# A change to a kernel

A Trainium2 kernel in raw Bass. Each change is traced through the code before it is run; then its result is given, and at the end why.

## The inputs

From the reference program:

~~~python
kernel_name = 'mk_adaln_d1_jaxref_r4_22f9aa'
~~~

The reference program's inputs, by name, type and shape:

~~~text
L0_attn_x: float32 [2, 1024, 512]
L0_attn_Wq: float32 [512, 512]
L0_attn_Wk: float32 [32, 512]
L0_attn_Wv: float32 [32, 512]
L0_attn_Wo: float32 [512, 512]
L0_attn_w_pre: float32 [512]
L0_attn_w_qn: float32 [32]
L0_attn_w_kn: float32 [32]
L0_ffn_router_weight: float32 [64, 512]
L0_ffn_e_bias: float32 [64]
L0_ffn_w_gate: float32 [64, 512, 176]
L0_ffn_w_up: float32 [64, 512, 176]
L0_ffn_w_down: float32 [64, 176, 512]
L0_ffn_sh_gate: float32 [512, 176]
L0_ffn_sh_up: float32 [512, 176]
L0_ffn_sh_down: float32 [176, 512]
L0_c: float32 [2, 512]
L0_wmod: float32 [512, 3072]
~~~

## The kernel

This version passes the check below. Parts that the changes do not touch are left out, as marked.

~~~python
import concourse.bass as bass
from concourse import mybir
from contextlib import ExitStack
B, S, D = 2, 1024, 512
H, HD = 16, 32
P = 128
NTOK = B * S
TPB = S // P
NT = NTOK // P
KC = D // P
GH = 4
NG = H // GH
E, EI, TOPK, GROUPS, TOPG = 64, 176, 8, 8, 4
CAP = 2 * 1024 * TOPK // E
HALVES = CAP // P
# ... lines 16 to 19 left out
IA = 112
IB = EI - IA
# ... lines 22 to 28 left out
CW = 256
CT = CW // P
CPB = S // CW
NCHUNK = NTOK // CW
QK = 3 * HD + 2
# ... lines 34 to 41 stand in the diff
C_COS = P
C_SIN = C_COS + TPB * HD
C_EROW = C_SIN + TPB * HD
# ... lines 45 to 47 left out
def build_program(nc, x, c_t, wmod, wq_t, wkv_t, wo_t, w_pre, w_qn, w_kn, router_t, e_bias,
# ... lines 49 to 56 left out
    ctx = ExitStack()
    with ctx:
        def sem(name):
            return ctx.enter_context(nc.semaphore(name))
        def sb(where, name, shape, dt=f32):
            return where.enter_context(nc.sbuf_tensor(name, shape, dt))
        xres = sb(ctx, "xres", [P, NT, D])
        con = sb(ctx, "con", [P, NCONST])
        mods = sb(ctx, "mods", [P, 3, B, D])
        mcol = sb(ctx, "mcol", [P, 2, KC, B])
        ident_b = sb(ctx, "ident_b", [P, P], bf16)
        bias_b = sb(ctx, "bias_b", [P, P], bf16)
        upper_b = sb(ctx, "upper_b", [P, P], bf16)
        ones_b = sb(ctx, "ones_b", [P, P], bf16)
        ones = sb(ctx, "ones", [P, HD])
        mhalf = sb(ctx, "mhalf", [P, NT + 1])
        tokid = sb(ctx, "tokid", [P, NT], i32)
        ebias = sb(ctx, "ebias", [P, E])
        wkq = sb(ctx, "wkq", [P, HD])
        rw = sb(ctx, "rw", [P, KC, E])
        wo = sb(ctx, "wo", [P, KC, D])
# ... lines 78 to 98 stand in the diff
        ct_s = sb(pre, "ct_s", [P, KC, B])
        gate_t = sb(pre, "gate_t", [B, D])
# ... lines 101 to 106 left out
        silu_c = sb(pre, "silu_c", [P, KC, B])
        st = sb(pre, "st", [P, NT, 6])
# ... lines 109 to 114 stand in the diff
        score = sb(att, "score", [P, RT, E])
        biased = sb(att, "biased", [P, RT, E])
        hi4 = sb(att, "hi4", [P, RG, 4])
        lo4 = sb(att, "lo4", [P, RG, 4])
        hi2 = sb(att, "hi2", [P, RG, 2])
# ... lines 120 to 143 left out
        v_sb = sb(att, "v_sb", [P, B, TPB, HD])
        sums_s = sb(att, "sums_s", [P, 2, CW])
        scratch = sb(att, "scratch", [P, D])
        st2 = sb(att, "st2", [P, 2, 6])
        mv2 = sb(att, "mv2", [P, 2, 2])
        ve2 = sb(att, "ve2", [P, 2])
        rstd2 = sb(att, "rstd2", [P, 2])
# ... lines 151 to 154 left out
        rr = sb(att, "rr", [P, H + 1])
# ... lines 156 to 194 left out
        ps = ctx.enter_context(nc.psum_tensor("ps", [P, 8, 512], f32))
        def pair(n):
            return ps[:, 2 * n:2 * n + 2, :]
        ga, sbias, cscale = (mods[:, n, :, :] for n in range(3))
        ident = con[:, C_ID:C_ID + P]
# ... lines 200 to 204 left out
        s_mod_in = sem("s_mod_in")
        s_rows_in = [sem(f"s_rows_in{k}") for k in range(2)]
        s_small = sem("s_small")
        s_x = [sem(f"s_x{b}") for b in range(B)]
        s_slot_init = sem("s_slot_init")
        s_init = sem("s_init")
        s_weights = sem("s_weights")
        s_h2_out = [sem(f"s_h2_out{p}") for p in range(2)]
        s_wts, s_wts_out = sem("s_wts"), sem("s_wts_out")
        s_slot = sem("s_slot")
        s_slots_in = sem("s_slots_in")
        s_sh_w = sem("s_sh_w")
        s_wu = [sem(f"s_wu{p}") for p in range(2)]
        s_wd = [sem(f"s_wd{p}") for p in range(2)]
        s_xg = [sem(f"s_xg{r}") for r in range(RING)]
        s_eg = [sem(f"s_eg{r}") for r in range(RING)]
        s_added = [sem(f"s_added{p}") for p in range(2)]
        s_acc_a = [sem(f"s_acc_a{c}") for c in range(NF)]
        s_acc_b = [sem(f"s_acc_b{c}") for c in range(NF)]
        s_out = sem("s_out")
        s_silu, s_mod, s_modv, s_ready = (sem(n) for n in ("s_silu", "s_mod", "s_modv", "s_ready"))
        s_zero = sem("s_zero")
        s_rows, s_rows_out, s_gates = sem("s_rows"), sem("s_rows_out"), sem("s_gates")
        (s_var, s_rstd, s_xn, s_xT, s_hT, s_q, s_qk, s_square, s_rope, s_ms, s_rr, s_parts, s_pack, s_packT, s_mm,
         s_max, s_nmax, s_st, s_qT) = (sem("s_" + n) for n in (
# ... lines 230 to 235 stand in the diff
         s_pay) = (sem("s_" + n) for n in (
             "oss", "oms", "orstd", "at", "atd", "var2", "rstd2", "h2", "h2t", "h2T", "lg", "ex", "sel", "pos",
             "pay"))
        s_T, s_xa, s_xd, s_gu, s_act, s_hidden, s_hh, s_hid, s_dn, s_ya, s_yd = (sem("s_e" + n) for n in (
            "T", "xa", "xd", "gu", "act", "hidden", "hh", "hid", "dn", "ya", "yd"))
        s_guh, s_gul, s_dh, s_dl, s_shh, s_shl = (sem("s_" + n) for n in (
            "guh", "gul", "dh", "dl", "shh", "shl"))
        s_fin = sem("s_fin")
        s_yfree = sem("s_yfree")
        s_step = sem("s_step")
        def hold(eng, semaphore, value):
            eng.wait_ge(semaphore, value)
            eng.sem_inc(s_step, 1)
        def accumulator(e):
            return e % 2 if e < E - SERIAL else 1
        def adds_before(e, a):
            return sum(accumulator(k) == a for k in range(e))
        def xtile(t):
            return xres[:, t, :]
# ... lines 255 to 270 stand in the diff
        def keys(q):
            return CT * (q % CPB + 1)
        def steps_before(q):
            return sum(NG * keys(k) for k in range(q))
        def steps_at(m, lag=0):
            found = []
            for q in range(NCHUNK):
                start = (CT * q + CT) * H + OFFSET + lag
                for n in range(NG * keys(q)):
                    if start + n * CT * H // (NG * keys(q)) == m:
                        found.append((q, n // keys(q), n % keys(q)))
            return found
        def step_of(q, g, kt):
# ... lines 284 to 289 stand in the diff
            return ps[:, S_BANK + n % 2, :].rearrange("p (a k) -> p a k", a=2)
        SLOTTED = 16 * RT * TOPK
        ROUTE_AT = [(RT * r + 8) * H + 6 for r in range(NR)]
        FILL_AT = [(RT * r + 9) * H + 8 for r in range(NR)]
        block = ctx.enter_context(nc.Block())
        @block.sync
        def _(sp):
# ... lines 297 to 300 left out
            def load_x(c):
                sp.dma_start(xres[:, XT * c:XT * c + XT, :], xv[:, XT * c:XT * c + XT, :])\
                  .then_inc(s_x[c * XT // TPB], 16)
            for c in range(TPB // XT):
# ... lines 305 to 315 left out
            for b in range(B):
                sp.dma_start(mods[:, :, b, :], rows_dram[b, 0:3 * D].rearrange("(n d) -> n d", d=D).unsqueeze(0)
                             .to_broadcast([P, 3, D])).then_inc(s_gates, 16)
# ... lines 319 to 324 left out
            sp.dma_start(h2_dram[NTOK:NTOK + EXTRA, :].rearrange("(t p) n -> p t n", p=P),
                         zeros[:, 0:D + E].unsqueeze(1).to_broadcast([P, EXTRA // P, D + E])).then_inc(s_init, 16)
            for p in range(2):
                sp.dma_start(acc_dram[p].rearrange("(t p) n -> p t n", p=P),
                             zeros[:, 0:D].unsqueeze(1).to_broadcast([P, (NTOK + EXTRA) // P, D])).then_inc(s_init, 16)
            for t in range(NT):
                sp.wait_ge(s_h2, t + 1)
# ... lines 332 to 349 left out
            for n in range(NSH):
                if n == RING:
                    sp.wait_ge(s_pay, NR)
                    for b in range(B):
                        sp.dma_start(gb[:, b, :], rows_dram[b, 3 * D:4 * D].unsqueeze(0).to_broadcast([P, D])).then_inc(s_gb, 16)
# ... lines 355 to 378 left out
        def _(pool):
            def inv_sqrt(dst, src, n):
                return pool.tensor_tensor(dst, src, mhalf[:, 0:n], ALU.pow)
# ... lines 382 to 387 left out
                    in_=pay[:, ii:ii + 1], in_offset=None).then_inc(s_slot, 16)
            pool.memset(h2[:, :, :], 0.0).then_inc(s_zero, 1)
# ... lines 390 to 400 stand in the diff
                inv_sqrt(rstd2[:, slot:slot + 1], ve2[:, slot:slot + 1], 1).then_inc(s_rstd2, 1)
            def causal(q, g, kt):
                n = step_of(q, g, kt)
                pool.wait_ge(s_exp, 2 * n + 2)
                at = first_query(q, kt)
                tile = probs[:, n % PROBS, :, at:at + P]
                pool.affine_select(out=tile, in_=tile, compare_op=ALU.is_ge, fill=0.0, base=0,
                                   pattern=[[0, GH], [1, P]], channel_multiplier=-1).then_inc(s_mask, 1)
            def row_rms(q):
                pool.wait_ge(s_oms, q + 1)
                inv_sqrt(orstd[:, q % 2, :], oms[:, :], CT).then_inc(s_orstd, 1)
            for t in range(FIRST, LAST + 1):
                a, odd = t - 4 - t % 2, t % 2
                for h in range(H):
# ... lines 415 to 420 stand in the diff
                        head_rms(t + 1)
                    if h == 13 and not odd and 0 <= a < NT:
                        row_rms(a // CT)
# ... lines 424 to 438 left out
            def gather(e):
                r = (e + NSH) % RING
                pool.wait_ge(s_xd, e + NSH - RING + 1)
                for h in range(HALVES):
                    at = e * HALVES + h
                    pool.indirect_dma_start(
                        out=xg[r][:, h, :], out_offset=None, in_=h2_dram,
                        in_offset=bass.IndirectOffsetOnAxis(ap=slots[:, at:at + 1], axis=0)).then_inc(s_eg[r], 16)
            def add_rows(e):
# ... lines 448 to 450 left out
                pool.sem_inc(s_yfree, 1)
# ... lines 452 to 455 left out
                for h in range(HALVES):
                    at = e * HALVES + h
                    pool.indirect_dma_start(
                        out=acc_dram[a], out_offset=bass.IndirectOffsetOnAxis(ap=slots[:, at:at + 1], axis=0),
                        in_=y[e % 2][:, h, :], in_offset=None, compute_op=ALU.add).then_inc(s_added[a], 16)
# ... lines 461 to 467 left out
        def _(act):
# ... lines 469 to 472 left out
            act.dma_start(ebias[:, :], e_bias.unsqueeze(0).to_broadcast([P, E])).then_inc(s_small, 16)
            act.dma_start(wqn_s[:, :], w_qn.unsqueeze(0).to_broadcast([P, HD])).then_inc(s_small, 16)
            act.dma_start(wkn_s[:, :], w_kn.unsqueeze(0).to_broadcast([P, HD])).then_inc(s_small, 16)
            act.dma_start(wq[:, :, :], wq_t).then_inc(s_weights, 16)
            act.dma_start(wkv[:, :, :], wkv_t).then_inc(s_weights, 16)
            act.dma_start(wo[:, :, :], wo_t).then_inc(s_weights, 16)
            act.dma_start(rw[:, :, :], router_t).then_inc(s_weights, 16)
            act.wait_ge(s_mod_in, 32)
            act.activation(silu_c[:, :, :], ct_s[:, :, :], ACT.Silu).then_inc(s_silu, 1)
# ... lines 482 to 491 stand in the diff
                b, i = divmod(t, TPB)
                if t:
                    act.wait_ge(s_rope, t)
                act.wait_ge(s_kv, t + 1)
                act.activation(qk[:, H, :], ps[:, X_BANK, 0:HD], ACT.Copy)
                act.activation(v_sb[:, b, i, :], ps[:, X_BANK, HD:2 * HD], ACT.Copy).then_inc(s_kve, 1)
            def query_out(t):
# ... lines 499 to 504 stand in the diff
                act.activation(sq[:, :, :], qk[:, :, :], ACT.Square).then_inc(s_square, 1)
            def pack_out(t):
                b, i = divmod(t, TPB)
                act.wait_ge(s_pack, t + 1)
                if t >= 2:
                    act.wait_ge(s_mm, pieces_before(t - 1))
                act.activation(qpT[:, t % 2, :, :], ps[:, Y_BANK, :].rearrange("p (g t) -> p g t", t=P), ACT.Copy)
                act.activation(kT[0:QK, b, i * P:i * P + P], ps[0:QK, X_BANK, 0:P], ACT.Copy)
            def keys_out(t):
                i = t % TPB
                if t and i == 0:
# ... lines 516 to 522 stand in the diff
                if q4 == 0 and t == CT:
                    act.wait_ge(s_rows_out, 16)
                if q4 == 0 and q >= 2:
                    act.wait_ge(s_sc, 2 * steps_before(q - 1))
                act.wait_ge(s_st, t * NG + q4 + 1)
                at = t % CT * P
                act.activation(qT[q % 2][0:QK, GH * q4:GH * q4 + GH, at:at + P],
                               ps[0:QK, X_BANK + q4 % 2, :].rearrange("p (g t) -> p g t", t=P), ACT.Copy).then_inc(s_qT, 1)
            def exponentials(q, g, kt):
                n, off = step_of(q, g, kt), first_query(q, kt)
# ... lines 533 to 551 stand in the diff
                act.wait_ge(s_h2t, t + 1)
                act.activation(h2T[:, :, :], ps[:, Z_BANK, :].rearrange("p (c t) -> p c t", t=P), ACT.Copy)\
                   .then_inc(s_h2T, 1)
            def logits_out(t):
                if t >= RT:
                    act.wait_ge(s_exr, t // RT)
# ... lines 558 to 563 stand in the diff
                    for q, g, kt in steps_at(t * H + h):
                        exponentials(q, g, kt)
                    for q, g, kt in steps_at(t * H + h, LAG):
                        if kt == keys(q) - 1:
                            copy_out(q, g)
                    if 2 <= h < 2 + NG and 0 <= t - 1 < NT:
                        stack_out(t - 1, h - 2)
                    if 0 <= t + 2 < NT:
                        if h == 8:
                            key_value_out(t + 2)
                        if h == 10:
# ... lines 575 to 580 stand in the diff
                        if h == 14:
                            pack_out(t + 1)
# ... lines 583 to 595 left out
            def rows_hi(n, p):
                hold(act, s_gu, n + 1)
                act.wait_ge(s_T, n + 3)
                act.activation(x_hi[p][:, :, :].rearrange(flat), pair(0).rearrange(flat), ACT.Copy).then_inc(s_xa, 1)
# ... lines 600 to 642 left out
            def weighted(e, p):
                hold(act, s_yfree, e + 1)
                hold(act, s_dn, e + NSH + 3)
                act.activation(y[p][:, 0, :], ps[:, 6, :], ACT.Copy,
                               scale=weight[:, ds(e * HALVES, 1)]).then_inc(s_ya, 1)
# ... lines 648 to 664 left out
        def _(pe):
            pe.wait_ge(s_silu, 1)
            for m in range(2):
                for cc in range(KC):
                    for k in range(KC):
                        col = (m * KC + cc) * B
                        last = pe.matmul(ps[:, 0, col:col + B], wmod_a[:, k, m * D + cc * P:m * D + (cc + 1) * P],
# ... lines 672 to 676 left out
            def turn_x(t):
                pe.wait_ge(s_xn, t + 1)
# ... lines 679 to 685 stand in the diff
                    pe.wait_ge(s_hT, t + 1)
                    if t >= 2:
# ... lines 688 to 701 stand in the diff
                pe.wait_ge(s_parts, t + 1)
                pe.wait_ge(s_hT, min(t + 3, NT))
                pe.wait_ge(s_kve, min(t + 2, NT))
                pe.wait_ge(s_qk, min(t + 2, NT))
# ... lines 706 to 715 stand in the diff
                for n, first, heads, lo, hi in pieces_at(i, h):
                    if n == 0:
                        pe.wait_ge(s_packT, t + 1)
# ... lines 719 to 736 stand in the diff
                for j in range(GH):
                    last = pe.transpose(ps[0:QK, X_BANK + q4 % 2, j * P:(j + 1) * P], qs[:, t % 2, GH * q4 + j, :], ident)
                last.then_inc(s_st, 1)
            def scores(q, g, kt):
                b, off, n = q // CPB, first_query(q, kt), step_of(q, g, kt)
                if g == 0 and kt == 0:
                    pe.wait_ge(s_qT, CT * (q + 1) * NG)
                for pr in range(2):
                    if 2 * n + pr >= 2:
                        pe.wait_ge(s_exp, 2 * n + pr - 1)
# ... lines 747 to 766 stand in the diff
                    pe.wait_ge(s_ex, CT * q)
                for j in range(CT):
                    for g in range(NG):
                        rows_q = oT[:, q % 2, g, j * P:(j + 1) * P]
                        last = pe.matmul(ps[:, Z_BANK, j * P:(j + 1) * P], rows_q, rows_q, start=(g == 0),
                                         stop=(g == NG - 1))
                last.then_inc(s_oss, 1)
            def out_project(t, half):
                q, j = divmod(t, CT)
# ... lines 776 to 779 left out
                for g in (2 * half, 2 * half + 1):
                    last = pe.matmul(ps[:, Z_BANK, :], oT[:, q % 2, g, j * P:(j + 1) * P], wo[:, g, :], start=(g == 0),
                                     stop=(g == NG - 1))
                if half:
                    last.then_inc(s_at, 1)
            def turn(t):
                pe.wait_ge(s_h2, t + 1)
# ... lines 787 to 796 left out
            def count(r):
# ... lines 798 to 802 left out
                for i in range(RT):
                    dst = ps[:, Z_BANK, i * E:(i + 1) * E]
                    pe.matmul(dst, ones_b[:, :], seen_b[:, :], start=True, stop=False)
                    for before in range(i):
                        pe.matmul(dst, ones_b[:, :], sel_b[:, before, :], start=False, stop=False)
# ... lines 808 to 816 left out
            for t in range(FIRST, LAST + 1):
                a, odd = t - 4 - t % 2, t % 2
                for h in range(H):
                    if 0 <= t < NT:
                        row_max(t, h)
# ... lines 822 to 828 stand in the diff
                        stack(t - 1, h - 2)
                    if 0 <= t + 2 < NT:
# ... lines 831 to 859 left out
            pe.sem_inc(s_T, 2)
            pe.sem_inc(s_gu, 2)
            pe.sem_inc(s_dn, 2)
# ... lines 863 to 871 left out
            def up(n, p, w_hi, w_lo):
                pe.wait_ge(s_hidden, n + 1)
                pe.wait_ge(s_xa, n + 1)
                both = (ps[:, 4 + p, 0:CAP], IA, 2 * IB)
# ... lines 876 to 941 left out
        def _(dve):
            dve.memset(kpad[:, :, :].bitcast(f32), 0.0)
            dve.memset(ones[:, :], 1.0)
# ... lines 945 to 948 left out
            def statistics(b):
                dve.wait_ge(s_x[b], 16 * (TPB // XT))
                for t in range(b * TPB, (b + 1) * TPB):
                    dve.bn_stats(st[:, t, :], xres[:, t, :])
                dve.drain()
                for t in range(b * TPB, (b + 1) * TPB):
# ... lines 955 to 960 stand in the diff
            dve.tensor_copy(ident_b[:, :], ident)
            dve.tensor_copy(bias_b[:, :], mask_s[:, 0:P])
            dve.tensor_copy(upper_b[:, :], mask_s[:, P:2 * P])
            dve.drain()
            dve.memset(ks[:, 3 * HD:QK], 1.0)
            dve.scalar_tensor_tensor(wkq[:, :], wqn_s[:, :], float(HD) ** -0.5, wkn_s[:, :], ALU.mult, ALU.mult)
            dve.drain()
            dve.sem_inc(s_ready, 1)
# ... lines 969 to 971 left out
            dve.tensor_scalar(mcol[:, 1, :, :], cols[:, 1, :, :], 1.0, None, ALU.add).then_inc(s_modv, 1)
            def modulation_row(n):
# ... lines 974 to 977 left out
                elif n == 2:
                    dve.tensor_scalar(dst, src, 1.0, None, ALU.add)
                else:
                    dve.drain()
                    dve.tensor_scalar(gate_t[:, :], src, 0.0, 0.5, ALU.is_ge, ALU.subtract)
                    dve.drain()
                    dve.scalar_tensor_tensor(gate_a[:, :], gate_t[:, :], 2.0, src, ALU.mult, ALU.mult)
                    dve.drain()
                    dve.tensor_scalar(gate_a[:, :], gate_a[:, :], 0.25, 2.0, ALU.max, ALU.mult)
                    dve.drain()
                    dve.tensor_tensor(dst, gate_t[:, :], gate_a[:, :], ALU.mult)
# ... lines 989 to 1001 stand in the diff
                shape = [P, H + 1, half]
                if n == 0:
                    dve.drain()
                    dve.wait_ge(s_kve, t + 1)
                    dve.wait_ge(s_qk, t + 1)
# ... lines 1007 to 1012 stand in the diff
                                      sin[:, i, half:HD].unsqueeze(1).to_broadcast(shape), ALU.mult)
                elif n == 2:
                    dve.wait_ge(s_square, t + 1)
                    dve.reduce_sum(ssq[:, :], sq[:, :, :], AX.X).then_inc(s_rope, 1)
                    dve.drain()
# ... lines 1018 to 1044 stand in the diff
                    dve.tensor_tensor(ks[:, HD:2 * HD].bitcast(f32r), t1[:, H, :], ks[:, 0:HD], ALU.subtract)\
                       .then_inc(s_parts, 1)
            def row_max(t, h):
                i = t % TPB
                for n, first, heads, lo, hi in pieces_at(i, h):
                    n += pieces_before(t)
                    dve.wait_ge(s_mm, n + 1)
                    dve.tensor_reduce(nmax[:, 1 if lo else 0, first:first + heads], max_view(n, heads, hi - lo), AX.X, ALU.max,
                                      negate=True).then_inc(s_max, 1)
            def end_max(t):
                q_parts = qs[:, t % 2, :, :]
                dve.drain()
                if t % TPB >= 4:
                    dve.tensor_tensor(nmax[:, 0, :], nmax[:, 0, :], nmax[:, 1, :], ALU.min)
                    dve.drain()
                dve.tensor_copy(q_parts[:, :, 3 * HD].bitcast(f32r), nmax[:, 0, :])
                dve.drain()
# ... lines 1062 to 1077 stand in the diff
                for j in range(CT):
                    dve.tensor_tensor_reduce(scratch[:, j * P:(j + 1) * P], ps[:, Z_BANK, j * P:(j + 1) * P], ident, 1.0, 0.0,
                                             ALU.mult, ALU.add, oms[:, j:j + 1])
                dve.drain()
                dve.tensor_scalar(oms[:, :], oms[:, :], 1.0 / D, RMS_EPS, ALU.mult, ALU.add).then_inc(s_oms, 1)
            def residual(t, n):
                q, j = divmod(t, CT)
                slot, xt = t % 2, xtile(t)
                dve.drain()
                if n == 0:
# ... lines 1088 to 1091 left out
                    dve.scalar_tensor_tensor(scratch[:, :], ps[:, Z_BANK, :], orstd[:, q % 2, j:j + 1], ga[:, t // TPB, :],
                                             ALU.mult, ALU.mult).then_inc(s_atd, 1)
                    dve.drain()
                    dve.tensor_tensor(xt, xt, scratch[:, :], ALU.add)
                else:
                    dve.bn_stats(st2[:, slot, :], xt)
                    dve.drain()
                    dve.bn_aggr(mv2[:, slot, :], st2[:, slot, :])
                    dve.drain()
                    dve.tensor_scalar(ve2[:, slot:slot + 1], mv2[:, slot, 1:2], LN_EPS, None, ALU.add).then_inc(s_var2, 1)
            def shift(t):
                slot, b = t % 2, t // TPB
                row = h2[:, slot, :]
                dve.wait_ge(s_rstd2, t + 1)
                if t == 0:
                    dve.wait_ge(s_init, 48)
# ... lines 1108 to 1118 stand in the diff
            hv = cmp_a[:, :, :, :].rearrange("p t a b -> p t (a b)")
            valid = cmp_b[:, :, :, :].rearrange("p t a b -> p t (a b)")
            key, pos = marked, score
            def route(r, n):
                v = biased[:, :, :].rearrange(grouped, m=GROUPS)
                gs = gsum[:, :, :]
                dve.drain()
                if n == 0:
                    dve.wait_ge(s_ex, RT * (r + 1))
                    dve.tensor_scalar(biased[:, :, :], ex[:, :, :], 1.0, None, ALU.add).then_inc(s_exr, 1)
                elif n == 1:
                    dve.reciprocal(score[:, :, :], biased[:, :, :])
                elif n == 2:
                    dve.tensor_tensor(biased[:, :, :], score[:, :, :], ebias[:, :].unsqueeze(1).to_broadcast(all_e), ALU.add)
# ... lines 1133 to 1186 left out
                elif n == 22:
                    dve.scalar_tensor_tensor(wts[:, :, :], wts[:, :, :], ROUTED_SCALE,
                                             wrec[:, :].unsqueeze(2).to_broadcast(all_e), ALU.mult, ALU.mult).then_inc(s_wts, 1)
# ... lines 1190 to 1205 left out
                elif n == 29:
# ... lines 1207 to 1209 left out
                    dve.scalar_tensor_tensor(miss8[:, :, :], key8[:, :, :], 0.0, trash, ALU.is_equal, ALU.mult)
                else:
                    dve.scalar_tensor_tensor(idx8[:, :, :], key8[:, :, :], -1.0, miss8[:, :, :], ALU.add, ALU.add)\
# ... lines 1213 to 1216 left out
            for cc in range(KC):
                dve.tensor_scalar(wo[:, cc, :], wo[:, cc, :], wpre[:, cc:cc + 1], None, ALU.mult)
            dve.drain()
            dve.sem_inc(s_ready, 1)
            for t in range(FIRST, LAST + 1):
                a, odd = t - 4 - t % 2, t % 2
                for h in range(H):
                    m = t * H + h
                    if h == 0 and 0 <= t - 1 < NT:
                        end_max(t - 1)
                    if 0 <= t < NT:
# ... lines 1228 to 1236 stand in the diff
                        if h < 2:
                            residual(a, h)
# ... lines 1239 to 1244 left out
                    if not odd and 0 <= a < NT and h == 12:
                        mean_square(a // CT)
                    if 0 <= t + 1 < NT:
                        if 1 <= h <= 4:
# ... lines 1249 to 1256 stand in the diff
                                route(r, n)
            for n in range(ROUTED):
                route(NR - 1, n)
            dve.drain()
            for p in range(2):
                dve.memset(hid_lo[p][IB:2 * IB, 1, :].bitcast(f32), 0.0)
            dve.drain()
            dve.sem_inc(s_hidden, 2)
            flat = "p a n -> p (a n)"
            def lo_part(dst, whole, hi):
                return dve.tensor_tensor(dst[:, :, :].rearrange(flat), whole[:, :, :].rearrange(flat),
                                         hi[:, :, :].bitcast(f32).rearrange(flat), ALU.subtract)
# ... lines 1269 to 1277 left out
            def hidden_lo(n, p):
# ... lines 1279 to 1282 left out
                dve.drain()
# ... lines 1284 to 1301 left out
            def shared_out(n, p, b):
                dve.wait_ge(s_gb, 16 * B)
                dve.wait_ge(s_dn, n + 3)
                for h, done in enumerate((s_ya, s_yd)):
                    dve.tensor_tensor(y[p][:, h, :], ps[:, 6 + h, :], b, ALU.mult).then_inc(done, 1)
                dve.drain()
# ... lines 1308 to 1310 left out
                dve.drain()
# ... lines 1312 to 1332 left out
            def weighted(e, p):
                dve.wait_ge(s_yfree, e + 1)
                dve.wait_ge(s_dn, e + NSH + 3)
                dve.tensor_scalar(y[p][:, 1, :], ps[:, 7, :], weight[:, ds(e * HALVES + 1, 1)], None,
                                  ALU.mult).then_inc(s_yd, 1)
# ... lines 1338 to 1343 left out
            def add_gated(c, arrived, acc):
# ... lines 1345 to 1347 left out
                dve.drain()
# ... lines 1349 to 1363 left out
            dve.drain()
            for c in range(NF):
                add_gated(c, s_acc_b, acc_b).then_inc(s_fin, 1)
def shape_constants(np):
# ... lines 1368 to 1384 left out
    slot = (NTOK + (np.arange(E * HALVES) % HALVES)[None, :] * P + p[:, None]).astype(np.int32)
    return con, masks, tokid, slot
def kernel(**inputs):
# ... lines 1388 to 1392 left out
    con, masks, tokid, slot = shape_constants(np)
# ... lines 1394 to 1423 left out
~~~

## The check

Each version is built for the chip and then run in the instruction-level simulator with its race detector on. The run must end, and the outputs must be finite and agree with the reference within bounds. A version can fail by a data race, a semaphore race, a deadlock, NaN or inf, wrong values, a read of memory that it has not written, or a refusal by the build. The simulator fills memory that was never written with NaN and refuses most reads of bytes that still belong to an earlier tile.

## Change 1, to the kernel above

~~~diff
--- before.py
+++ after.py
@@ -34,8 +34,9 @@
 RT = 4
 XT = 4
 NR = NT // RT
-PROBS = 3
+PROBS = 4
 LAG = 2
+LN_EXP_SET = 6
 OFFSET = 6
 FIRST, LAST = -3, NT + 4
 C_ID = 0
@@ -78,21 +79,19 @@
         mv = sb(ctx, "mv", [P, NT, 2])
         ve = sb(ctx, "ve", [P, NT])
         rstd = sb(ctx, "rstd", [P, NT])
+        center = sb(ctx, "center", [P, NT])
         att = ExitStack()
         kpad = sb(att, "kpad", [P, GH, S], f32r)
         qs = sb(att, "qs", [P, 2, H, QK])
         wq = sb(att, "wq", [P, KC, D])
         wkv = sb(att, "wkv", [P, KC, 2 * HD])
         ks = sb(att, "ks", [P, QK])
-        kh4 = sb(att, "kh4", [P, GH, HD])
-        qh = sb(att, "qh", [P, H, HD])
         qpT = sb(att, "qpT", [P, 2, NG, P], f32r)
         qk = sb(att, "qk", [P, H + 1, HD])
         t1 = sb(att, "t1", [P, H + 1, HD])
         t2 = sb(att, "t2", [P, H + 1, HD])
-        qr = sb(att, "qr", [P, H + 1, HD])
-        xn = sb(att, "xn", [P, 2, D])
-        hT = sb(att, "hT", [P, 2, KC, P])
+        xn = sb(att, "xn", [P, D])
+        hT = sb(att, "hT", [P, KC, P])
         pre = ExitStack()
         wmod_a = sb(pre, "wmod_a", [P, KC, 2 * D])
         wmod_b = sb(pre, "wmod_b", [P, KC, 4 * D])
@@ -109,6 +108,7 @@
         pre.close()
         qT = [sb(att, f"qT{p}", [P, H, CW], f32r) for p in range(2)]
         probs = sb(att, "probs", [P, PROBS, GH, CW])
+        both = sb(att, "both", [P, GH, CW])
         oT = sb(att, "oT", [P, 2, NG, CW])
         RG = RT * GROUPS
         ex = sb(att, "ex", [P, RT, E])
@@ -230,6 +230,7 @@
              "var", "rstd", "xn", "xT", "hT", "q", "qk", "square", "rope", "ms", "rr", "parts", "pack", "packT", "mm",
              "max", "nmax", "st", "qT"))
         s_sc, s_exp, s_mask, s_pv, s_on, s_div = (sem("s_" + n) for n in ("sc", "exp", "mask", "pv", "on", "div"))
+        s_both, s_bsum, s_rec, s_t2, s_hi2 = (sem("s_" + n) for n in ("both", "bsum", "rec", "t2", "hi2"))
         s_kv, s_kve, s_exr, s_posr = (sem("s_" + n) for n in ("kv", "kve", "exr", "posr"))
         s_gb = sem("s_gb")
         (s_oss, s_oms, s_orstd, s_at, s_atd, s_var2, s_rstd2, s_h2, s_h2t, s_h2T, s_lg, s_ex, s_sel, s_pos,
@@ -255,16 +256,25 @@
         def rows(b, tile):
             return tile[:, ds(b, 1), :].rearrange("p a n -> p (a n)")
         S_BANK, PV_BANK, Z_BANK, MAX_BANK, X_BANK, Y_BANK = 0, 2, 3, 4, 6, 7
+        def heads_in(width):
+            return min(GH, 512 // width)
         def pieces(i):
-            return H // 2 if i < 2 else H if i < 4 else 2 * H
+            width = (i + 1) * P
+            if width <= 512:
+                return H // heads_in(width)
+            return H + H // heads_in(width - 512)
         def pieces_before(t):
             return sum(pieces(k % TPB) for k in range(t))
         def pieces_at(i, h):
-            if i < 2:
-                return [(h // 2, h, 2, 0, (i + 1) * P)] if h % 2 == 0 else []
-            if i < 4:
-                return [(h, h, 1, 0, (i + 1) * P)]
-            return [(2 * h, h, 1, 0, 512), (2 * h + 1, h, 1, 512, (i + 1) * P)]
+            width = (i + 1) * P
+            if width <= 512:
+                k = heads_in(width)
+                return [(h // k, h, k, 0, width)] if h % k == 0 else []
+            k = heads_in(width - 512)
+            found = [(h + h // k, h, 1, 0, 512)]
+            if h % k == k - 1:
+                found.append((h + h // k + 1, h + 1 - k, k, 512, width))
+            return found
         def max_view(n, heads, width):
             bank = ps[:, MAX_BANK + n % 2, :].rearrange("p (a k) -> p a k", a=heads)
             return bank[:, :, 0:width]
@@ -284,6 +294,15 @@
             return steps_before(q) + g * keys(q) + kt
         def masks_before(q, g, kt):
             return (q * NG + g) * CT + (kt - (keys(q) - CT))
+        def pairs_added(q, g, k):
+            before = sum(NG * (keys(c) // 2 - 1) for c in range(q)) + g * (keys(q) // 2 - 1)
+            return before + min(k, keys(q) // 2 - 1)
+        def pairs_freed(n):
+            for q in range(NCHUNK):
+                for g in range(NG):
+                    for k in range(keys(q) // 2):
+                        if step_of(q, g, 2 * k) == (n - PROBS) // 2 * 2:
+                            return pairs_added(q, g, k + 1)
         def first_query(q, kt):
             return max(0, kt - (keys(q) - CT)) * P
         def unit_bank(n):
@@ -390,11 +409,20 @@
             for b in range(B):
                 tiles = slice(b * TPB, (b + 1) * TPB)
                 pool.wait_ge(s_var, b + 1)
-                inv_sqrt(rstd[:, tiles], ve[:, tiles], TPB).then_inc(s_rstd, 1)
+                inv_sqrt(rstd[:, tiles], ve[:, tiles], TPB)
+                pool.drain()
+                pool.tensor_tensor(center[:, tiles], center[:, tiles], rstd[:, tiles], ALU.mult).then_inc(s_rstd, 1)
             pool.wait_ge(s_slot_init, 16)
             def head_rms(t):
                 pool.wait_ge(s_ms, t + 1)
                 inv_sqrt(rr[:, :], ms[:, :], H + 1).then_inc(s_rr, 1)
+            def add_pair(q, g, k):
+                n = step_of(q, g, 2 * k)
+                pool.wait_ge(s_exp, 2 * n + 4)
+                if pairs_added(q, g, k):
+                    pool.wait_ge(s_bsum, pairs_added(q, g, k))
+                pool.tensor_tensor(both[:, :, :], probs[:, n % PROBS, :, :], probs[:, (n + 1) % PROBS, :, :], ALU.add)\
+                    .then_inc(s_both, 1)
             def tile_rstd(t):
                 slot = t % 2
                 pool.wait_ge(s_var2, t + 1)
@@ -415,6 +443,9 @@
                     for q, g, kt in steps_at(t * H + h):
                         if kt >= keys(q) - CT:
                             causal(q, g, kt)
+                    for q, g, kt in steps_at(t * H + h, 1):
+                        if kt % 2 and kt < keys(q) - CT:
+                            add_pair(q, g, kt // 2)
                     if h == 2 and odd and 0 <= a < NT:
                         tile_rstd(a)
                     if h == 5 and 0 <= t + 1 < NT:
@@ -482,10 +513,10 @@
             def modulate(t):
                 b = t // TPB
                 act.wait_ge(s_xT, t + 1)
-                if t >= 2:
-                    act.wait_ge(s_q, t - 1)
+                if t:
+                    act.wait_ge(s_q, t)
                 for cc in range(KC):
-                    last = act.activation(hT[:, t % 2, cc, :], ps[:, X_BANK, cc * P:(cc + 1) * P], ACT.Identity,
+                    last = act.activation(hT[:, cc, :], ps[:, X_BANK, cc * P:(cc + 1) * P], ACT.Identity,
                                           bias=mcol[:, 0, cc, b:b + 1], scale=mcol[:, 1, cc, b:b + 1])
                 last.then_inc(s_hT, 1)
             def key_value_out(t):
@@ -499,6 +530,18 @@
                 act.wait_ge(s_q, t + 1)
                 act.activation(qk[:, 0:H, :], ps[:, Y_BANK, :].rearrange("p (h d) -> p h d", d=HD), ACT.Copy)\
                    .then_inc(s_qk, 1)
+            def normalise(t):
+                if t % TPB == 0:
+                    act.wait_ge(s_rstd, t // TPB + 1)
+                if t:
+                    act.wait_ge(s_xT, t)
+                act.activation(xn[:, :], xtile(t), ACT.Identity, bias=center[:, t:t + 1], scale=rstd[:, t:t + 1])\
+                   .then_inc(s_xn, 1)
+            def second_high(t):
+                act.wait_ge(s_t2, t + 1)
+                if t >= 2:
+                    act.wait_ge(s_st, (t - 1) * NG)
+                act.activation(qs[:, t % 2, :, HD:2 * HD].bitcast(f32r), t2[:, 0:H, :], ACT.Copy).then_inc(s_hi2, 1)
             def squares(t):
                 act.wait_ge(s_kve, t + 1)
                 act.wait_ge(s_qk, t + 1)
@@ -516,7 +559,7 @@
                     act.wait_ge(s_mm, pieces_before(t))
                 for j in range(GH):
                     r = slice(HD * j, HD * j + HD)
-                    last = act.activation(kpad[r, j, i * P:i * P + P], ps[r, X_BANK, P:2 * P], ACT.Copy)
+                    last = act.activation(kpad[r, j, i * P:i * P + P], ps[0:HD, X_BANK, 0:P], ACT.Copy)
                 last.then_inc(s_packT, 1)
             def stack_out(t, q4):
                 q = t // CT
@@ -533,19 +576,24 @@
                 if n == 0:
                     act.wait_ge(s_rows_out, 16)
                 if n >= PROBS:
-                    act.wait_ge(s_pv, n - PROBS + 1)
+                    act.wait_ge(s_pv, (n - PROBS) // 2 + 1)
+                    if pairs_freed(n):
+                        act.wait_ge(s_both, pairs_freed(n))
                 for pr in range(2):
                     act.wait_ge(s_sc, 2 * n + pr + 1)
                     act.activation(probs[:, n % PROBS, 2 * pr:2 * pr + 2, off:CW], unit_bank(2 * n + pr)[:, :, off:CW],
                                    ACT.Exp).then_inc(s_exp, 1)
             def copy_out(q, g):
-                act.wait_ge(s_pv, step_of(q, g, keys(q) - 1) + 1)
+                act.wait_ge(s_pv, step_of(q, g, keys(q) - 1) // 2 + 1)
                 if q >= 2:
                     act.wait_ge(s_at, CT * (q - 1))
                 if q * NG + g >= 2:
                     act.wait_ge(s_div, q * NG + g - 1)
-                act.activation(oT[:, q % 2, g, :], ps[:, PV_BANK, 0:CW], ACT.Copy)
-                act.activation(sums_s[:, g % 2, :], ps[:, PV_BANK, CW:2 * CW], ACT.Copy).then_inc(s_on, 1)
+                total = sums_s[:, g % 2, :]
+                act.activation(total, ps[:, PV_BANK, CW:2 * CW], ACT.Ln)
+                act.activation(oT[:, q % 2, g, :], ps[:, PV_BANK, 0:CW], ACT.Copy).then_inc(s_on, 1)
+                act.wait_ge(s_on, q * NG + g + 1)
+                act.activation(total, total, ACT.Exp, scale=-1.0).then_inc(s_rec, 1)
             def rows_T(t):
                 if t:
                     act.wait_ge(s_lg, t)
@@ -558,6 +606,7 @@
                 act.wait_ge(s_lg, t + 1)
                 act.activation(ex[:, t % RT, :], ps[:, Z_BANK, 0:E], ACT.Exp, scale=-1.0).then_inc(s_ex, 1)
             act.wait_ge(s_modv, 1)
+            act.add_instruction(mybir.InstLoadActFuncSet(name=nc.get_next_instruction_name(), act_func_set_id=LN_EXP_SET))
             for t in range(FIRST, LAST + 1):
                 a, odd = t - 4 - t % 2, t % 2
                 for h in range(H):
@@ -575,6 +624,10 @@
                             query_out(t + 2)
                         if h == 11:
                             squares(t + 2)
+                    if h == 7 and 0 <= t + 3 < NT:
+                        normalise(t + 3)
+                    if h == 9 and 0 <= t + 1 < NT:
+                        second_high(t + 1)
                     if h == 12 and 0 <= t + 3 < NT:
                         modulate(t + 3)
                     if 0 <= t + 1 < NT:
@@ -679,7 +732,7 @@
                 if t:
                     pe.wait_ge(s_kve, t)
                 for cc in range(KC):
-                    last = pe.transpose(ps[:, X_BANK, cc * P:(cc + 1) * P], xn[:, t % 2, cc * P:(cc + 1) * P], ident)
+                    last = pe.transpose(ps[:, X_BANK, cc * P:(cc + 1) * P], xn[:, cc * P:(cc + 1) * P], ident)
                 last.then_inc(s_xT, 1)
             def project_kv(t, cc):
                 if cc == 0:
@@ -688,14 +741,14 @@
                         pe.wait_ge(s_packT, t - 1)
                     if t >= 3:
                         pe.wait_ge(s_qT, (t - 3) * NG + 3)
-                last = pe.matmul(ps[:, X_BANK, 0:2 * HD], hT[:, t % 2, cc, :], wkv[:, cc, :], start=(cc == 0),
+                last = pe.matmul(ps[:, X_BANK, 0:2 * HD], hT[:, cc, :], wkv[:, cc, :], start=(cc == 0),
                                  stop=(cc == KC - 1))
                 if cc == KC - 1:
                     last.then_inc(s_kv, 1)
             def project_q(t, cc):
                 if cc == 0 and t >= 3:
                     pe.wait_ge(s_qT, (t - 2) * NG)
-                last = pe.matmul(ps[:, Y_BANK, :], hT[:, t % 2, cc, :], wq[:, cc, :], start=(cc == 0), stop=(cc == KC - 1))
+                last = pe.matmul(ps[:, Y_BANK, :], hT[:, cc, :], wq[:, cc, :], start=(cc == 0), stop=(cc == KC - 1))
                 if cc == KC - 1:
                     last.then_inc(s_q, 1)
             def pack(t):
@@ -706,10 +759,9 @@
                 if t >= 2:
                     pe.wait_ge(s_qT, (t - 1) * NG)
                 pe.transpose(ps[0:QK, X_BANK, 0:P], ks[:, :], ident)
-                pe.transpose(ps[:, X_BANK, P:2 * P], kh4[:, :, :].rearrange("p j d -> p (j d)"), ident)
                 for g in range(NG):
                     last = pe.transpose(ps[:, Y_BANK, g * P:(g + 1) * P],
-                                        qh[:, GH * g:GH * g + GH, :].rearrange("p j d -> p (j d)"), ident)
+                                        t2[:, GH * g:GH * g + GH, :].rearrange("p j d -> p (j d)"), ident)
                 last.then_inc(s_pack, 1)
             def row_max(t, h):
                 i = t % TPB
@@ -719,18 +771,19 @@
                     n += pieces_before(t)
                     if n >= 2:
                         pe.wait_ge(s_max, n - 1)
-                    view = max_view(n, heads, hi - lo)
+                    view, diagonal = max_view(n, heads, hi - lo), hi == (i + 1) * P
                     for a in range(heads):
-                        diagonal = hi == (i + 1) * P
                         last = pe.matmul(view[:, a, :], qpT[:, t % 2, (first + a) // GH, :],
-                                         kpad[:, (first + a) % GH, lo:hi], start=True, stop=not diagonal)
-                        if diagonal:
-                            last = pe.matmul(view[:, a, hi - lo - P:hi - lo], ident_b[:, :], bias_b[:, :], start=False,
-                                             stop=True)
+                                         kpad[:, (first + a) % GH, lo:hi], start=(a == 0),
+                                         stop=(a == heads - 1 and not diagonal))
+                    if diagonal:
+                        last = pe.matmul(view[:, :, hi - lo - P:hi - lo], ident_b[:, :],
+                                         bias_b[:, :].unsqueeze(1).to_broadcast([P, heads, P]), start=False, stop=True)
                     last.then_inc(s_mm, 1)
             def stack(t, q4):
                 if q4 == 0:
                     pe.wait_ge(s_nmax, t + 1)
+                    pe.wait_ge(s_hi2, t + 1)
                     pe.wait_ge(s_packT, min(t + 2, NT))
                 if q4 >= 2:
                     pe.wait_ge(s_qT, t * NG + q4 - 1)
@@ -747,20 +800,35 @@
                     head = GH * g + 2 * pr
                     pe.matmul(unit_bank(2 * n + pr)[:, :, off:CW], kT[0:QK, b, kt * P:kt * P + P],
                               qT[q % 2][0:QK, head:head + 2, off:CW], start=True, stop=True).then_inc(s_sc, 1)
-            def values(q, g, kt):
-                b, off, n = q // CPB, first_query(q, kt), step_of(q, g, kt)
-                if kt == 0 and q * NG + g:
+            def values(q, g, k):
+                b, n, last_pair = q // CPB, step_of(q, g, 2 * k), keys(q) // 2 - 1
+                if k == 0 and q * NG + g:
                     pe.wait_ge(s_on, q * NG + g)
-                if kt >= keys(q) - CT:
-                    pe.wait_ge(s_mask, masks_before(q, g, kt) + 1)
+                if k == last_pair:
+                    pe.wait_ge(s_mask, masks_before(q, g, 2 * k + 1) + 1)
                 else:
-                    pe.wait_ge(s_exp, 2 * n + 2)
-                for left, at in ((v_sb[:, b, kt, :], 0), (ones[:, :], CW)):
+                    pe.wait_ge(s_exp, 2 * n + 4)
+                for kt in (2 * k, 2 * k + 1):
+                    off = first_query(q, kt)
                     for j in range(GH):
-                        last = pe.matmul(ps[HD * j:HD * j + HD, PV_BANK, at + off:at + CW], left,
-                                         probs[:, n % PROBS, j, off:CW], start=(kt == 0 and at == 0),
-                                         stop=(kt == keys(q) - 1 and at == CW))
-                last.then_inc(s_pv, 1)
+                        last = pe.matmul(ps[HD * j:HD * j + HD, PV_BANK, off:CW], v_sb[:, b, kt, :],
+                                         probs[:, (n + kt % 2) % PROBS, j, off:CW], start=(kt == 0), stop=False)
+                if k:
+                    pe.wait_ge(s_both, pairs_added(q, g, k))
+                    for j in range(GH):
+                        last = pe.matmul(ps[HD * j:HD * j + HD, PV_BANK, CW:2 * CW], ones[:, :], both[:, j, :],
+                                         start=False, stop=False)
+                    last.then_inc(s_bsum, 1)
+                if k == last_pair:
+                    for kt in (2 * k, 2 * k + 1):
+                        off = first_query(q, kt)
+                        for j in range(GH):
+                            last = pe.matmul(ps[HD * j:HD * j + HD, PV_BANK, CW + off:2 * CW], ones[:, :],
+                                             probs[:, (n + kt % 2) % PROBS, j, off:CW], start=False, stop=(kt % 2 == 1))
+                if k == 0 or k == last_pair:
+                    last.then_inc(s_pv, 1)
+                else:
+                    pe.sem_inc(s_pv, 1)
             def gram(q):
                 pe.wait_ge(s_div, (q + 1) * NG)
                 if q:
@@ -822,7 +890,8 @@
                     for q, g, kt in steps_at(t * H + h):
                         scores(q, g, kt)
                     for q, g, kt in steps_at(t * H + h, LAG):
-                        values(q, g, kt)
+                        if kt % 2:
+                            values(q, g, kt // 2)
                     if t == 1:
                         modulation_row(h // KC, h % KC)
                     if 2 <= h < 2 + NG and 0 <= t - 1 < NT:
@@ -955,6 +1024,7 @@
                     dve.bn_aggr(mv[:, t, :], st[:, t, :])
                 dve.drain()
                 tiles = slice(b * TPB, (b + 1) * TPB)
+                dve.tensor_scalar(center[:, tiles], mv[:, tiles, 0], -1.0, None, ALU.mult)
                 dve.tensor_scalar(ve[:, tiles], mv[:, tiles, 1], LN_EPS, None, ALU.add).then_inc(s_var, 1)
             statistics(0)
             dve.wait_ge(s_small, 112)
@@ -989,13 +1059,6 @@
                 if n == 3:
                     dve.drain()
                     dve.sem_inc(s_rows, 1)
-            def normalise(t):
-                if t % TPB == 0:
-                    dve.wait_ge(s_rstd, t // TPB + 1)
-                if t >= 2:
-                    dve.wait_ge(s_xT, t - 1)
-                dve.tensor_scalar(xn[:, t % 2, :], xtile(t), mv[:, t, 0:1], rstd[:, t:t + 1],
-                                  ALU.subtract, ALU.mult).then_inc(s_xn, 1)
             half = HD // 2
             def rotate(t, n):
                 i = t % TPB
@@ -1007,6 +1070,9 @@
                     dve.tensor_tensor(t1[:, :, :], qk[:, :, :], cos[:, i, :].unsqueeze(1).to_broadcast([P, H + 1, HD]),
                                       ALU.mult)
                 elif n == 1:
+                    if t:
+                        dve.wait_ge(s_hi2, t)
+                        dve.wait_ge(s_pack, t)
                     dve.tensor_tensor(t2[:, :, 0:half], qk[:, :, half:HD],
                                       sin[:, i, 0:half].unsqueeze(1).to_broadcast(shape), ALU.mult)
                     dve.tensor_tensor(t2[:, :, half:HD], qk[:, :, 0:half],
@@ -1018,27 +1084,24 @@
                     dve.tensor_scalar(ms[:, :], ssq[:, :], 1.0 / HD, RMS_EPS, ALU.mult, ALU.add).then_inc(s_ms, 1)
                 else:
                     dve.drain()
-                    dve.tensor_tensor(qr[:, :, :], t1[:, :, :], t2[:, :, :], ALU.add)
+                    dve.tensor_tensor(t1[:, :, :], t1[:, :, :], t2[:, :, :], ALU.add)
             def split(t, n):
                 q_parts = qs[:, t % 2, :, :]
                 dve.drain()
                 if n == 0:
                     dve.wait_ge(s_rr, t + 1)
-                    dve.tensor_tensor(t2[:, :, :], qr[:, :, :], rr[:, :].unsqueeze(2).to_broadcast([P, H + 1, HD]),
-                                      ALU.mult)
+                    dve.tensor_tensor(t2[:, :, :], t1[:, :, :], rr[:, :].unsqueeze(2).to_broadcast([P, H + 1, HD]),
+                                      ALU.mult).then_inc(s_t2, 1)
                 elif n == 1:
                     if t >= 2:
                         dve.wait_ge(s_st, (t - 1) * NG)
                     dve.tensor_copy(q_parts[:, :, 0:HD].bitcast(f32r), t2[:, 0:H, :])
-                    dve.tensor_copy(q_parts[:, :, HD:2 * HD].bitcast(f32r), t2[:, 0:H, :])
                     dve.tensor_tensor(t1[:, H, :], t2[:, H, :], wkq[:, :], ALU.mult)
                 elif n == 2:
                     if t:
                         dve.wait_ge(s_pack, t)
-                    dve.tensor_copy(qh[:, :, :].bitcast(f32r), t2[:, 0:H, :])
                     dve.tensor_copy(ks[:, 0:HD].bitcast(f32r), t1[:, H, :])
                     dve.tensor_copy(ks[:, 2 * HD:3 * HD].bitcast(f32r), t1[:, H, :])
-                    dve.tensor_copy(kh4[:, :, :].bitcast(f32r), t1[:, H, :].unsqueeze(1).to_broadcast([P, GH, HD]))
                 else:
                     dve.tensor_tensor(q_parts[:, :, 2 * HD:3 * HD].bitcast(f32r), t2[:, 0:H, :], q_parts[:, :, 0:HD],
                                       ALU.subtract)
@@ -1062,16 +1125,9 @@
                 dve.tensor_tensor(q_parts[:, :, 3 * HD + 1].bitcast(f32r), nmax[:, 0, :], q_parts[:, :, 3 * HD],
                                   ALU.subtract).then_inc(s_nmax, 1)
                 dve.drain()
-            def divide(q, g, n):
-                total = sums_s[:, g % 2, :]
-                if n == 0:
-                    dve.wait_ge(s_on, q * NG + g + 1)
-                if n < CT:
-                    piece = total[:, n * P:(n + 1) * P]
-                    dve.reciprocal(piece, piece)
-                else:
-                    dve.drain()
-                    dve.tensor_tensor(oT[:, q % 2, g, :], oT[:, q % 2, g, :], total, ALU.mult).then_inc(s_div, 1)
+            def divide(q, g):
+                dve.wait_ge(s_rec, q * NG + g + 1)
+                dve.tensor_tensor(oT[:, q % 2, g, :], oT[:, q % 2, g, :], sums_s[:, g % 2, :], ALU.mult).then_inc(s_div, 1)
             def mean_square(q):
                 dve.wait_ge(s_oss, q + 1)
                 dve.drain()
@@ -1108,11 +1164,9 @@
                 if t >= 2:
                     dve.wait_ge(s_h2_out[slot], 16 * (t // 2))
                     dve.wait_ge(s_h2t, t - 1)
-                dve.tensor_scalar(row, xtile(t), mv2[:, slot, 0:1], rstd2[:, slot:slot + 1], ALU.subtract, ALU.mult)
+                dve.scalar_tensor_tensor(row, xtile(t), mv2[:, slot, 0:1], cscale[:, b, :], ALU.subtract, ALU.mult)
                 dve.drain()
-                dve.tensor_tensor(row, row, cscale[:, b, :], ALU.mult)
-                dve.drain()
-                dve.tensor_tensor(row, row, sbias[:, b, :], ALU.add).then_inc(s_h2, 1)
+                dve.scalar_tensor_tensor(row, row, rstd2[:, slot:slot + 1], sbias[:, b, :], ALU.mult, ALU.add).then_inc(s_h2, 1)
             all_e = [P, RT, E]
             grp = [P, RT, GROUPS, GROUPS]
             grouped = "p t (g m) -> p (t g) m"
@@ -1228,9 +1282,8 @@
                         row_max(t, h)
                     for q in range(NCHUNK):
                         for g in range(NG):
-                            n = m - ((CT * q + CT) * H + OFFSET + H // 2 * (g + 1) + LAG)
-                            if 0 <= n <= CT:
-                                divide(q, g, n)
+                            if m == (CT * q + CT) * H + OFFSET + H // 2 * (g + 1) + LAG + 1:
+                                divide(q, g)
                     if 1 <= t <= 2 and (t - 1) * H + h in (4, 8, 12, 16):
                         modulation_row(((t - 1) * H + h) // 4 - 1)
                     if odd and 0 <= a < NT:
@@ -1249,8 +1302,6 @@
                             rotate(t + 1, h - 1)
                         if 8 <= h <= 11:
                             split(t + 1, h - 8)
-                    if h == 7 and 0 <= t + 3 < NT:
-                        normalise(t + 3)
                     for r in range(NR - 1):
                         for n in range(ROUTED):
                             if m == ROUTE_AT[r] + n // 2 + (1 if n >= COUNTED else 0):
~~~

### Trace

1. The diff, in order.
 - Constants: `PROBS` 3 to 4, `LN_EXP_SET = 6`.
 - SBUF: `center` and `both` are new; `kh4`, `qh`, `qr` go; `xn` and `hT` become single.
 - Semaphores: five new ones (`s_both, s_bsum, s_rec, s_t2, s_hi2`).
 - Row-max pieces are regrouped in banks 4 and 5.
 - Helpers `pairs_added` and `pairs_freed` are added.
 - Pool: `center` product and `add_pair`.
 - ACT: `modulate` wait, `normalise`, `second_high`, `keys_out` source, exp waits, `copy_out` with Ln/Exp, a table load.
 - PE: single `xn`/`hT`, `pack` from `t2`, `row_max` grouping, `stack` wait, `values` by pairs.
 - DVE: `center`, `rotate`, `split`, `divide`, `shift`.

2. Space. Removed bytes per partition: 512 + 2048 + 2176 + 2048 + 2048 = 8832. Added: `probs` 4096, `both` 4096, `center` 64, so 8256. The total shrinks. `qT0` still covers exactly `wmod_a` (16 KiB). `probs` and `both` lie on `pre` memory; their first writes follow `s_rows_out`, directly for exp 0 and through `s_exp` for Pool.

3. Pieces. i=0: 4 heads, 4 pieces. i=1: 8. i=2,3: 16. i=4: 16+4=20. i=5: 24. i=6,7: 32. For i=4, k=4: h=0..3 give 0..3, then h=3 gives piece 4 for heads 0..3, and h=4 gives 4+1=5. For i=7, k=1: 2h and 2h+1. The numbering is gap-free on PE and DVE alike.

4. Do grouped heads destroy one another? Only a=0 has `start=True`. The Trainium skill's PSUM page says this clears the bits of the whole bank in the written quadrants, and a later matmul without the flag overwrites where the bit is clear. Heads 1..3 use disjoint columns, so they overwrite; the diagonal bias, [128, heads, 128] and at most 512 columns, then adds. The result is right.

5. Centre path. DVE drains after `bn_aggr`, writes `center = -mean`, then `ve` increments `s_var`. Pool takes rstd, drains, multiplies, increments `s_rstd`. ACT computes rstd*x - mean*rstd, equal to the old form. `xres` is rewritten by `residual` only after the attention chain that depends on `s_xn`.

6. Single `xn` and `hT`. `normalise(t)` waits `s_xT >= t`, so the transposes of t-1 are complete. `modulate(t)` waits `s_q >= t`, the last projection of t-1; kv matmuls precede or are already retired by `s_kve` before `turn_x`. In loop t, ACT empties query t+2 at h=10 and modulates t+3 at h=12, so no cycle appears.

7. `t2` now lives longer. Readers on other engines are `second_high` (ACT) and `pack` (PE). `rotate(t,1)` waits `s_hi2 >= t` and `s_pack >= t` before overwriting it; at t=0 there is no earlier reader. `stack` waits `s_hi2 >= t+1`. The in-place `t1` sum follows a drain. PE transposes unrounded `t2`, and the copy into f32r `qpT` rounds it.

8. `keys_out` reads `ps[0:HD, X_BANK, 0:P]`, the transposed first 32 columns of `ks`, which `split` 2 fills with the same rounded key as `kh4`. Does `project_kv`, which writes columns 0..63, now hit it? In loop t+1 it handles tile t+3 and waits `s_packT >= t+2`, meaning `keys_out(t+1)` is done. `stack(t)` waits the same value. Closed.

9. Pair sums, q=3 (8 keys, pairs 0..3). k=0: V matmuls with start at kt=0 clear the bank's bits. k=1: `both` of pair 0 overwrites columns 256..511. k=2 adds pair 1. k=3 adds pair 2, then both masked tiles, offsets 0 and 128. All eight keys are counted once. For q=0 the only pair is last: two ones passes, the first full width. Pool's add k waits `s_bsum >= before+k`, so the old `both` was consumed; PE waits `s_both` at before+k.

10. Does that handshake close a cycle? With 8 keys, step 2k-1 is at slot s. Pool at s+1 waits the PE sum at s+2. PE meanwhile needs exp of step 2k, which needs only pair k-2's values (slot s) and pair k-2's add, already earlier on Pool. The score matmuls at s+2 therefore run and Pool is released.

11. `pe.sem_inc(s_pv, 1)` for middle pairs follows matmuls without a drain. Can ACT overwrite `probs` early? The PSUM page of the Trainium skill warns that a sequencer increment may fire with matmuls in flight, so this increment alone proves nothing. Exp n=2m also waits `s_sc >= 2n+1`. Values of pair m-2 are issued at slot(2m-3)+2, and slot(2m) is at least slot(2m-3)+3, since a step takes one slot or more. That score matmul is thus issued after those V matmuls, and the TensorE page has matmuls complete in program order. The memory hazard closes through `s_sc`. Pool's read closes through `pairs_freed`.

12. Can the early increment mislead another `s_pv` wait? `copy_out` needs the complete count through its last pair, and the next group's first values wait `s_on`, so no later increment can fill in. Intermediate exp waits might be met by an overtaking increment, yet step 11 protects the data. How strictly the detector treats this mixture is a remaining risk.

13. `copy_out`. Ln reads the positive sums, Copy reads V results and increments `s_on`, ACT waits its own `s_on`, then Exp with scale -1 gives the reciprocal. `divide` waits `s_rec`; copy is at start+8(g+1)+1 at the latest with 8 keys, divide at +3. Reuse of `sums_s` waits `s_div`. The Trainium skill names a set holding exp and ln, but does not give its id, so 6 cannot be confirmed.

14. `shift`: (x-mean)*cscale, drain, times rstd plus sbias, algebraically the same. `both` inside `up` is a local there and leaves the closure of `values` alone.

15. No certain fault stands. The riskiest new access is the Exp write into a `probs` slot whose middle-pair V matmuls are signalled on `s_pv` only by `sem_inc`; `act.wait_ge(s_sc, 2 * n + pr + 1)` closes it. The table id and the detector's view of `s_pv` keep some doubt. The forecast is a pass.

Verdict before the run: it passes the check (chance of passing: 72 in 100).

### Result

The version passed the check. It also gave the right result on a Trainium2 chip.

## Why change 1 passed

A near version failed with a data race:

~~~text
RaceCondition: Single-core race (core 0)
READ(sums_s) without proper synchronization with prior op WRITE(sums_s) which is Activation instruction #94, but this READ is only synchronized with Activation instructions through #91.
Prior Instruction I-2224 : ACT Activation out=[dt.float32@sums_s_set:[[512, 128], [1, 256]]] in=[dt.float32@ps_set+1280:[[4096, 128], [1, 256]], 0, 1, 0] func=ActivationFunctionType.Ln  update:S[s_on]++1
Current Instruction I-2225 : ACT Activation out=[dt.float32@sums_s_set:[[512, 128], [1, 256]]] in=[dt.float32@sums_s_set:[[512, 128], [1, 256]], 0, -1, 0] func=ActivationFunctionType.Exp  update:S[s_rec]++1
~~~

From that version to this one:

~~~diff
--- before.py
+++ after.py
@@ -590,7 +590,8 @@
                 if q * NG + g >= 2:
                     act.wait_ge(s_div, q * NG + g - 1)
-                act.activation(oT[:, q % 2, g, :], ps[:, PV_BANK, 0:CW], ACT.Copy)
                 total = sums_s[:, g % 2, :]
-                act.activation(total, ps[:, PV_BANK, CW:2 * CW], ACT.Ln).then_inc(s_on, 1)
+                act.activation(total, ps[:, PV_BANK, CW:2 * CW], ACT.Ln)
+                act.activation(oT[:, q % 2, g, :], ps[:, PV_BANK, 0:CW], ACT.Copy).then_inc(s_on, 1)
+                act.wait_ge(s_on, q * NG + g + 1)
                 act.activation(total, total, ACT.Exp, scale=-1.0).then_inc(s_rec, 1)
             def rows_T(t):
~~~

The easiest place to break is `copy_out`, where two dependent activations now share `sums_s`. Ln writes `total`, and `act.activation(total, total, ACT.Exp, scale=-1.0)` reads it back on the same engine. ScalarE's queue is FIFO, but the checker demands a wait or an explicit drain for such a read. The message shows that rule: the Exp read was synchronized only through Activation instruction #91, while the Ln write I-2224 is #94. The VectorE page of the Trainium skill reports the same kind of hazard from chip measurements, including a ScalarE accumulator output read stale as the next op's scale.

In the near version Ln carried `.then_inc(s_on, 1)`, but ACT waited on nothing between Ln and Exp. In the passing version Ln comes first, the Copy to `oT` carries the increment, and `act.wait_ge(s_on, q * NG + g + 1)` stands before Exp. Copy follows Ln in a strict FIFO queue, so its completion count also covers Ln; the accepted run agrees. For q=3, g=3 the wait is for 16, exactly the number of groups copied.

The other sides hold too. PE's next group waits `s_on`, which follows both reads of `PV_BANK`. DVE's `divide` waits `s_rec`, which Exp raises. Reuse of a `sums_s` slot waits `s_div`.

The trace in hindsight. The forecast was right. Step 13 holds the deciding fact, "ACT waits its own `s_on`, then Exp", but it treats the line as part of a sequence and never states the same-engine read-after-write that it prevents. Step 15 ranked the `probs` slots as the riskiest access instead; steps 11 and 12 close that one soundly. The recounts agree: 8832 bytes removed against 8256 added, 20 pieces for i=4, slots one apart with 8 keys. The pass settles the detector's view of the `s_pv` increments in this program. The correct results in the simulator and on the chip show that the load of table id 6 does no harm to the values in this kernel. The layout behind step 2 rests partly on left-out `pre` tensors.

To carry over. When one ScalarE instruction is replaced by two where the second reads what the first wrote, look for a wait or an explicit drain on that engine between them, the wait on a semaphore raised by the writer or by a later activation of its FIFO queue.
